# A change to a kernel

A Trainium2 kernel in Tile for eight cores. Each change is traced through the code before it is run; then its result is given, and at the end why.

## The inputs

From the reference program:

~~~python
kernel_name = 'mk_sandwich_d1_jaxref_r8_d6efd1'
_drawn_inputs = setup_float32
def setup_float32(seed: int=0):
    np.random.seed(seed)
    _w = jnp.asarray
    def _L0_attn_setup():
        import jax, jax.numpy as jnp
        import numpy as np
        K_FACTOR = 0.5
        key = jax.random.key(0)
        k1, k2, k3, k4 = jax.random.split(key, 4)
        B, S, H, I = (1, 256, 512, 1376)
        x = jax.random.normal(k1, (B, S, H), dtype=jnp.float32)
        w_gate = jax.random.normal(k2, (I, H), dtype=jnp.float32) * 0.02
        w_up = jax.random.normal(k3, (I, H), dtype=jnp.float32) * 0.02
        w_down = jax.random.normal(k4, (H, I), dtype=jnp.float32) * 0.02
        return {'x': x, 'w_gate': w_gate, 'w_up': w_up, 'w_down': w_down}
    _L0_attn_in = _L0_attn_setup()
    def _L0_ffn_setup():
        import jax, jax.numpy as jnp
        import numpy as np
        D = 512
        F = 1376
        B, S = (4, 256)
        key = jax.random.key(0)
        k_x, k_g, k_u, k_d = jax.random.split(key, 4)
        scale = 0.02
        return {'x': jax.random.normal(k_x, (B, S, D), dtype=jnp.float32), 'W_gate': jax.random.normal(k_g, (F, D), dtype=jnp.float32) * scale, 'W_up': jax.random.normal(k_u, (F, D), dtype=jnp.float32) * scale, 'W_down': jax.random.normal(k_d, (D, F), dtype=jnp.float32) * scale}
    _L0_ffn_in = _L0_ffn_setup()
    _d = {'L0_attn_x': _L0_attn_in['x'], 'L0_attn_w_gate': _L0_attn_in['w_gate'], 'L0_attn_w_up': _L0_attn_in['w_up'], 'L0_attn_w_down': _L0_attn_in['w_down'], 'L0_ffn_W_gate': _L0_ffn_in['W_gate'], 'L0_ffn_W_up': _L0_ffn_in['W_up'], 'L0_ffn_W_down': _L0_ffn_in['W_down']}
    _x0 = _d['L0_attn_x']
    _d['L0_attn_x'] = jax.random.normal(jax.random.fold_in(jax.random.key(0), 1), (4, 512, 512), dtype=_x0.dtype)
    del _x0
    return _d
def setup_float32(seed=0):
    import zlib
    import numpy as np
    out = dict(_drawn_inputs(seed))
    spreads = {}
    factors = {}
    for name, (base, spread) in spreads.items():
        noise = np.random.default_rng([zlib.crc32(name.encode()), seed]).standard_normal(out[name].shape)
        drawn = base * np.exp(spread * noise) if base else spread * noise
        out[name] = jnp.asarray(drawn.astype(out[name].dtype))
    for name, factor in factors.items():
        out[name] = (out[name] * factor).astype(out[name].dtype)
    return out
def setup_inputs():
    return {k: jnp.asarray(v).astype(jnp.bfloat16) for k, v in setup_float32(0).items()}
~~~

## The kernel

This version passes the check below.

~~~python
import concourse.bass as bass
from concourse import mybir
from concourse.masks import make_identity
from concourse.replica_groups import get_cc_xor_peer_info
AF = mybir.ActivationFunctionType
ALU = mybir.AluOpType
BF = mybir.dt.bfloat16
F32 = mybir.dt.float32
F16 = mybir.dt.float16
U16 = mybir.dt.uint16
I16 = mybir.dt.int16
H = 512
I = 1376
KEEP = I - I // 2
EPS = 1e-5
NSEG = 8
SEG = I // NSEG
WIN = 24
AIM = 10
GRID = 16384.0
T0 = 0.812 * GRID
G0 = GRID / 797.0
KAPPA = 20.0
BIG = 8388608.0
CHUNKS = [(0, 512), (512, 512), (1024, 352)]
IC = [(0, 96)] + [(96 + 128 * c, 128) for c in range(10)]
def input_shard_spec():
    return {"L0_attn_x": (("core_a", "core_b"), "hbm", None)}
def kernel(tc, ins, outs):
    nc = tc.nc
    x = ins["L0_attn_x"][:].flatten_outer_dims()
    out = outs[0][:].flatten_outer_dims()
    wg1, wu1, wd1 = ins["L0_attn_w_gate"], ins["L0_attn_w_up"], ins["L0_attn_w_down"]
    wg2, wu2, wd2 = ins["L0_ffn_W_gate"], ins["L0_ffn_W_up"], ins["L0_ffn_W_down"]
    with (
        tc.sbuf_pool(name="wts", bufs=1) as wp,
        tc.sbuf_pool(name="act", bufs=1) as ap,
        tc.sbuf_pool(name="small", bufs=1) as sp,
        tc.psum_pool(name="mm", bufs=6) as mm,
        tc.psum_pool(name="pt", bufs=2) as ptp,
    ):
        xs = []
        for t in range(2):
            xt = ap.tile([128, H], BF, name=f"x{t}")
            nc.sync.dma_start(out=xt[:], in_=x[t * 128:(t + 1) * 128, :])
            xs.append(xt)
        def load_up(w, name, chunks):
            wt = wp.tile([128, 4, I], BF, name=name)
            for c0, cn in chunks:
                nc.sync.dma_start_transpose(out=wt[:, :, c0:c0 + cn], in_=w[c0:c0 + cn, :])
            return wt
        def load_down(w, name):
            wt = wp.tile([128, 11, H], BF, name=name)
            nc.sync.dma_start_transpose(out=wt[:, 0:1, :], in_=w[:, 0:128])
            nc.sync.dma_start_transpose(out=wt[:, 1:11, :], in_=w[:, 96:I])
            return wt
        g1T = load_up(wg1, "g1T", CHUNKS)
        u1T = load_up(wu1, "u1T", CHUNKS)
        d1T = load_down(wd1, "d1T")
        g2T = load_up(wg2, "g2T", [(0, I)])
        u2T = load_up(wu2, "u2T", [(0, I)])
        d2T = load_down(wd2, "d2T")
        ident = sp.tile([128, 128], BF, name="ident")
        make_identity(nc, ident[:])
        ident16 = sp.tile([128, 128], F16, name="ident16")
        nc.vector.tensor_copy(out=ident16[:], in_=ident[:])
        nhalf = sp.tile([128, 1], F32, name="nhalf")
        nc.gpsimd.memset(nhalf[:], -0.5)
        nth0 = sp.tile([128, 1], F32, name="nth0")
        nc.gpsimd.memset(nth0[:], -T0)
        ones = sp.tile([128, 1], BF, name="ones")
        nc.gpsimd.memset(ones[:], 1.0)
        nmid = sp.tile([128, 1], F32, name="nmid")
        nc.gpsimd.memset(nmid[:], -32767.5)
        jidx = sp.tile([128, WIN], F32, name="jidx")
        nc.gpsimd.iota(jidx[:], pattern=[[-2, WIN]], base=-2, channel_multiplier=0,
                       allow_small_or_imprecise_dtypes=True)
        hT1 = []
        for t in range(2):
            hT = ap.tile([128, 11, 128], BF, name=f"hT{t}")
            hT1.append(hT)
        first = sp.tile([128, 1], F32, name="first")
        nc.scalar.activation(first[:], nhalf[:], AF.Silu)
        warm = mm.tile([128, 512], F32, name="ps")
        def keep_warm(n, src=None):
            src = ident[:] if src is None else src
            for _ in range(n):
                nc.tensor.matmul(warm[:, 0:src.shape[1]], ident[:], src, start=True, stop=True)
        def small(nm):
            return sp.tile([128, 1], F32, name=nm)
        made = {}
        def kept(pool, shape, dtype, name):
            if name not in made:
                made[name] = pool.tile(shape, dtype, name=name)
            return made[name]
        V, G, A, T = nc.vector, nc.gpsimd, nc.scalar, nc.tensor
        PERF = {mybir.EngineType.PE, mybir.EngineType.Activation, mybir.EngineType.DVE}
        HALF = [slice(0, 256), slice(256, 512)]
        def layer_stats(pss, st, nm, res):
            for g, ps in enumerate(pss):
                yield V.bn_stats(out=st[:, g, :], in_=ps)
            mv, rs, ve = [kept(sp, [128, n], F32, f"{k}{nm}") for k, n in (("mv", 2), ("rs", 1), ("ve", 1))]
            yield V.bn_aggr(out=mv[:], in_=st[:])
            yield V.tensor_scalar_add(ve[:], mv[:, 1:2], EPS)
            G.tensor_tensor(out=rs[:], in0=ve[:], in1=nhalf[:], op=ALU.pow)
            res.extend((mv, rs))
        def rstd(st, nm):
            mv, rs, ve = [kept(sp, [128, n], F32, f"{k}{nm}") for k, n in (("mv", 2), ("rs", 1), ("ve", 1))]
            V.bn_aggr(out=mv[:], in_=st[:])
            V.tensor_scalar_add(ve[:], mv[:, 1:2], EPS)
            G.tensor_tensor(out=rs[:], in0=ve[:], in1=nhalf[:], op=ALU.pow)
            return mv, rs
        def norm(src, mv, rs, nm):
            xn = kept(ap, [128, H], F16, f"xn{nm}")
            for f in HALF:
                V.tensor_scalar(out=xn[:, f], in0=src[:, f], scalar1=mv[:, 0:1], scalar2=rs[:],
                                op0=ALU.subtract, op1=ALU.mult)
            return xn
        def norm_T(xn, nm):
            xnT = kept(ap, [128, 4, 128], F16, f"xnT{nm}")
            tps = []
            for g in range(2):
                tp = ptp.tile([128, 4, 128], F16, name="pt")
                for k in range(2):
                    c = 2 * g + k
                    T.transpose(tp[:, k, :], xn[:, c * 128:(c + 1) * 128], ident16[:])
                tps.append(tp)
            A.copy(out=xnT[:, 0:2, :], in_=tps[0][:, 0:2, :])
            V.tensor_copy(out=xnT[:, 2:4, :], in_=tps[1][:, 0:2, :])
            return xnT
        s32 = [ap.tile([128, I], F32, name=f"s{t}") for t in range(2)]
        ab = [ap.tile([128, I], F32, name=f"abs{t}") for t in range(2)]
        key = [ap.tile([128, I], U16, name=f"key{t}") for t in range(2)]
        sm = [sp.tile([128, 2], F32, name=f"asum{t}") for t in range(2)]
        kap = [small(f"kap{t}") for t in range(2)]
        us = [ap.tile([128, I], F32, name=f"u{t}") for t in range(2)]
        su = [ap.tile([128, I], BF, name=f"su{t}") for t in range(2)]
        xnT, x1T = {}, {}
        def rows_mm(t, w, ci):
            c0, cn = CHUNKS[ci]
            ps = mm.tile([128, 512], F32, name="ps")
            for k in range(4):
                T.matmul(ps[:, :cn], xnT[t][:, k, :], w[:, k, c0:c0 + cn], start=(k == 0), stop=(k == 3))
            return ps[:, :cn]
        def cols(ci):
            return slice(CHUNKS[ci][0], CHUNKS[ci][0] + CHUNKS[ci][1])
        def gate(t, ci):
            ps = rows_mm(t, g1T, ci)
            A.activation(s32[t][:, cols(ci)], ps, AF.Silu)
        def abs_act(t, ci):
            A.activation(ab[t][:, cols(ci)], s32[t][:, cols(ci)], AF.Abs,
                         **({"accum_out": sm[t][:, ci:ci + 1]} if ci < 2 else {}))
        def abs_dve(t, ci):
            s = s32[t][:, cols(ci)]
            V.scalar_tensor_tensor(out=ab[t][:, cols(ci)], in0=s, scalar=-1.0, in1=s, op0=ALU.mult, op1=ALU.max,
                                   accum_out=sm[t][:, ci:ci + 1])
        def grid(t):
            tg, tm = small(f"tg{t}"), small(f"tm{t}")
            V.tensor_scalar(out=tg[:], in0=sm[t][:, 0:1], scalar1=sm[t][:, 1:2],
                            scalar2=1.0 / (GRID * 1024), op0=ALU.add, op1=ALU.mult)
            V.tensor_scalar_max(tm[:], tg[:], 1e-34)
            V.reciprocal(out=kap[t][:], in_=tm[:])
        def keys(eng, t, f):
            eng.tensor_scalar(out=key[t][:, f], in0=ab[t][:, f], scalar1=kap[t][:], scalar2=65535.0,
                              op0=ALU.mult, op1=ALU.min)
        def up_mm(t, ci):
            return rows_mm(t, u1T, ci)
        def up_out(t, ci, ps):
            A.copy(out=us[t][:, cols(ci)], in_=ps)
        def gated(t, ci):
            f = cols(ci)
            G.tensor_tensor(out=su[t][:, f], in0=us[t][:, f], in1=s32[t][:, f], op=ALU.mult)
        AK = float(AIM - KEEP)
        S = [dict(), dict()]
        both = {nm: sp.tile([128, 2], F32, name=nm) for nm in ("sg3", "off", "tau")}
        def sml(t, *names):
            for nm in names:
                S[t][nm] = both[nm][:, t:t + 1] if nm in both else small(f"{nm}_{t}")
            return [S[t][nm] for nm in names]
        def count_dve(t, th, init, p):
            junk = ap.tile([128, I], BF, name=f"junk{t}")
            (e,) = sml(t, f"e{p}")
            V.tensor_scalar(out=junk[:], in0=key[t][:], scalar1=th, scalar2=init,
                            op0=ALU.is_ge, op1=ALU.add, accum_out=e[:])
        def count_act(t, bias, p):
            junk = ap.tile([128, I], BF, name=f"junka{t}")
            (e,) = sml(t, f"sg{p}")
            if p < 3:
                A.activation(junk[:], ab[t][:], AF.Sign, bias=bias, scale=kap[t][:], accum_out=e[:])
            else:
                A.activation(junk[:], ys[t][:], AF.Sign, bias=bias, accum_out=e[:])
        def interleave(*gens):
            gens = list(gens)
            while gens:
                for g in list(gens):
                    if next(g, 0) == 0:
                        gens.remove(g)
        def step1(t):
            if t:
                e0, = sml(t, "e0")
                yield V.tensor_scalar(out=e0[:], in0=S[t]["sg0"][:], scalar1=0.5, scalar2=I / 2 + AK,
                                      op0=ALU.mult, op1=ALU.add)
            e0 = S[t]["e0"]
            k1, t1, nb1 = sml(t, "k1", "t1", "nb1")
            yield V.tensor_scalar(out=t1[:], in0=e0[:], scalar1=G0, scalar2=T0, op0=ALU.mult, op1=ALU.add)
            yield V.tensor_scalar(out=k1[:], in0=e0[:], scalar1=0.0, scalar2=-2 * KAPPA,
                                  op0=ALU.is_ge, op1=ALU.mult)
            if t:
                b1, cs1 = sml(t, "b1", "cs1")
                yield V.tensor_scalar_mul(b1[:], t1[:], -1.0)
            yield V.scalar_tensor_tensor(out=nb1[:], in0=k1[:], scalar=AK + KAPPA, in1=e0[:],
                                         op0=ALU.add, op1=ALU.subtract)
            if t:
                yield V.tensor_scalar_add(cs1[:], nb1[:], float(I / 2))
        def prep1(t):
            nb1, t1 = S[t]["nb1"], S[t]["t1"]
            gE0, nE0, nA1, B1, cE1 = sml(t, "gE0", "nE0", "nA1", "B1", "cE1")
            G.tensor_scalar(out=nE0[:], in0=nb1[:], scalar1=-AK, scalar2=None, op0=ALU.add)
            G.tensor_scalar(out=gE0[:], in0=nb1[:], scalar1=-G0, scalar2=G0 * AK, op0=ALU.mult, op1=ALU.add)
            G.tensor_tensor(out=nA1[:], in0=gE0[:], in1=nE0[:], op=ALU.mult)
            G.tensor_tensor(out=B1[:], in0=t1[:], in1=gE0[:], op=ALU.subtract)
            G.tensor_scalar(out=cE1[:], in0=nb1[:], scalar1=KAPPA, scalar2=None, op0=ALU.add)
        def step2(t):
            if t:
                e1, = sml(t, "e1")
                yield V.tensor_scalar(out=e1[:], in0=S[t]["sg1"][:], scalar1=0.5, scalar2=S[t]["cs1"][:],
                                      op0=ALU.mult, op1=ALU.add)
            e1, nE0, nA1, B1, cE1 = [S[t][k] for k in ("e1", "nE0", "nA1", "B1", "cE1")]
            rec1, k2, t2, nb2 = sml(t, "rec1", "k2", "t2", "nb2")
            yield V.reciprocal(out=rec1[:], in_=e1[:])
            yield V.tensor_scalar(out=k2[:], in0=e1[:], scalar1=nE0[:], scalar2=-2 * KAPPA,
                                  op0=ALU.is_ge, op1=ALU.mult)
            yield V.tensor_scalar(out=t2[:], in0=rec1[:], scalar1=nA1[:], scalar2=B1[:], op0=ALU.mult, op1=ALU.add)
            if t:
                b2, cs2 = sml(t, "b2", "cs2")
                yield V.tensor_scalar_mul(b2[:], t2[:], -1.0)
            yield V.scalar_tensor_tensor(out=nb2[:], in0=k2[:], scalar=cE1[:], in1=e1[:],
                                         op0=ALU.add, op1=ALU.subtract)
            if t:
                yield V.tensor_scalar_add(cs2[:], nb2[:], float(I / 2))
        def prep2(t):
            gE0, rec1, nb2, t2 = [S[t][k] for k in ("gE0", "rec1", "nb2", "t2")]
            ng1, E1, ngE1, nE1, A2, o2, o3 = sml(t, "ng1", "E1", "ngE1", "nE1", "A2", "o2", "o3")
            G.tensor_tensor(out=ng1[:], in0=gE0[:], in1=rec1[:], op=ALU.mult)
            G.tensor_scalar(out=E1[:], in0=nb2[:], scalar1=-1.0, scalar2=AK, op0=ALU.mult, op1=ALU.add)
            G.tensor_scalar(out=nE1[:], in0=nb2[:], scalar1=-AK, scalar2=None, op0=ALU.add)
            G.tensor_tensor(out=ngE1[:], in0=E1[:], in1=ng1[:], op=ALU.mult)
            G.tensor_tensor(out=A2[:], in0=ngE1[:], in1=nE1[:], op=ALU.mult)
            G.tensor_tensor(out=o2[:], in0=t2[:], in1=ngE1[:], op=ALU.add)
            G.tensor_scalar(out=o3[:], in0=o2[:], scalar1=-1.0, scalar2=32768.0 + (0.0 if t else BIG),
                            op0=ALU.mult, op1=ALU.add)
        def step3(t):
            if t:
                e2, = sml(t, "e2")
                yield V.tensor_scalar(out=e2[:], in0=S[t]["sg2"][:], scalar1=0.5, scalar2=S[t]["cs2"][:],
                                      op0=ALU.mult, op1=ALU.add)
            e2, A2, o3 = [S[t][k] for k in ("e2", "A2", "o3")]
            rec2, off = sml(t, "rec2", "off")
            if t == 0:
                S[t]["offb"] = off = small("offb")
            yield V.reciprocal(out=rec2[:], in_=e2[:])
            yield V.tensor_scalar(out=off[:], in0=rec2[:], scalar1=A2[:], scalar2=o3[:], op0=ALU.mult, op1=ALU.add)
        ys = [ap.tile([128, I], U16, name=f"y{t}") for t in range(2)]
        cand = [sp.tile([128, NSEG * 8], F32, name=f"cand{t}") for t in range(2)]
        rest = [sp.tile([128, NSEG * 8], F32, name=f"rest{t}") for t in range(2)]
        top = [sp.tile([128, WIN], F32, name=f"top{t}") for t in range(2)]
        def near(t):
            if t:
                V.tensor_scalar(out=ys[t][:], in0=ab[t][:], scalar1=kap[t][:], scalar2=S[t]["off"][:],
                                op0=ALU.mult, op1=ALU.add)
            else:
                V.tensor_scalar(out=ys[t][:], in0=key[t][:], scalar1=S[t]["offb"][:], scalar2=BIG,
                                op0=ALU.add, op1=ALU.subtract)
            count_act(t, nmid[:], 3)
        def seg(t, q):
            V.max(out=cand[t][:, q * 8:(q + 1) * 8], in_=ys[t][:].bitcast(I16)[:, q * SEG:(q + 1) * SEG])
        def best(t):
            left = cand[t]
            for r in range(WIN // 8):
                o = top[t][:, r * 8:(r + 1) * 8]
                yield V.max(out=o, in_=left[:])
                if r < WIN // 8 - 1:
                    src, left = left, rest[t]
                    yield V.match_replace(out=left[:], in_to_replace=o, in_values=src[:], imm_value=-40000.0)
        msk = [ap.tile([128, I], BF, name=f"msk{t}") for t in range(2)]
        def threshold(t):
            (tau,) = sml(t, "tau")
            jk = sp.tile([128, WIN], F32, name=f"jk{t}")
            V.scalar_tensor_tensor(out=jk[:], in0=jidx[:], scalar=S[t]["sg3"][:], in1=top[t][:],
                                   op0=ALU.is_equal, op1=ALU.mult, accum_out=tau[:])
        def mask(t):
            tau = S[t]["tau"]
            V.tensor_scalar(out=msk[t][:], in0=ys[t][:], scalar1=tau[:], scalar2=None, op0=ALU.is_ge)
        okr = sp.tile([128, 1], BF, name="okr")
        def settled():
            mx, c1, c2, c3, c4, c5, c6 = [sp.tile([128, 2], F32, name=f"chk{i}") for i in range(7)]
            sg, off, tau = [both[k] for k in ("sg3", "off", "tau")]
            for t in range(2):
                V.tensor_reduce(out=mx[:, t:t + 1], in_=cand[t][:].rearrange("p (q e) -> p q e", e=8)[:, :, 7],
                                axis=mybir.AxisListType.X, op=ALU.max)
            V.tensor_scalar(out=c1[:], in0=sg[:], scalar1=-2.0 * WIN - 0.5, scalar2=None, op0=ALU.is_ge)
            V.tensor_scalar(out=c2[:], in0=off[:], scalar1=32768.0 - 2048.0, scalar2=None, op0=ALU.is_le)
            V.tensor_tensor(out=c3[:], in0=mx[:], in1=tau[:], op=ALU.is_le)
            V.scalar_tensor_tensor(out=c4[:], in0=sg[:], scalar=-1.0, in1=c1[:], op0=ALU.is_le, op1=ALU.mult)
            V.scalar_tensor_tensor(out=c5[:], in0=off[:], scalar=32768.0 - 60000.0, in1=c2[:],
                                   op0=ALU.is_ge, op1=ALU.mult)
            V.tensor_tensor(out=c6[:], in0=c3[:], in1=c4[:], op=ALU.mult)
            V.tensor_tensor(out=c1[:], in0=c5[:], in1=c6[:], op=ALU.mult)
            V.tensor_tensor(out=okr[:], in0=c1[:, 0:1], in1=c1[:, 1:2], op=ALU.mult)
        def bisect(t):
            th, tn, c, g, b = [small(f"{nm}_{t}") for nm in ("rth", "rtn", "rc", "rg", "rb")]
            junk = ap.tile([128, I], BF, name=f"junkr{t}")
            def count(sign):
                if t:
                    A.activation(junk[:], ab[t][:], AF.Sign, bias=tn[:], accum_out=c[:])
                else:
                    V.tensor_scalar(out=junk[:], in0=ab[t][:], scalar1=tn[:], scalar2=0.0,
                                    op0=ALU.is_ge, op1=ALU.add, accum_out=c[:])
            enough = float(2 * KEEP - I) if t else float(KEEP)
            sign = -1.0 if t else 1.0
            V.memset(th[:], 2.0 ** -64)
            for k in range(6, -1, -1):
                f = 2.0 ** (1 << k)
                V.tensor_scalar(out=tn[:], in0=th[:], scalar1=sign * f, scalar2=None, op0=ALU.mult)
                yield count(sign)
                V.tensor_scalar(out=g[:], in0=c[:], scalar1=enough, scalar2=f - 1.0, op0=ALU.is_ge, op1=ALU.mult)
                V.scalar_tensor_tensor(out=th[:], in0=g[:], scalar=1.0, in1=th[:], op0=ALU.add, op1=ALU.mult)
            V.tensor_copy(out=b[:], in_=th[:])
            for k in range(1, 14):
                V.scalar_tensor_tensor(out=tn[:], in0=b[:], scalar=2.0 ** -k, in1=th[:], op0=ALU.mult, op1=ALU.add)
                if t:
                    V.tensor_scalar(out=tn[:], in0=tn[:], scalar1=-1.0, scalar2=None, op0=ALU.mult)
                yield count(sign)
                V.tensor_scalar(out=g[:], in0=c[:], scalar1=enough, scalar2=2.0 ** -k, op0=ALU.is_ge, op1=ALU.mult)
                V.scalar_tensor_tensor(out=th[:], in0=b[:], scalar=g[:], in1=th[:], op0=ALU.mult, op1=ALU.add)
            V.scalar_tensor_tensor(out=hs[t][:], in0=ab[t][:], scalar=th[:], in1=su[t][:],
                                   op0=ALU.is_ge, op1=ALU.mult)
        GROUPS = [(0, 4), (4, 4), (8, 3)]
        hs = [ap.tile([128, I], BF, name=f"h{t}") for t in range(2)]
        def hcols(gi):
            b0, n = GROUPS[gi]
            return slice(IC[b0][0], IC[b0 + n - 1][0] + IC[b0 + n - 1][1])
        def hidden(eng, t, gi):
            f = hcols(gi)
            eng.tensor_tensor(out=hs[t][:, f], in0=msk[t][:, f], in1=su[t][:, f], op=ALU.mult)
        def hidden_T(t, gi, spare=True):
            b0, m = GROUPS[gi]
            if gi < 2 or not spare:
                tp = ptp.tile([128, 4, 128], BF, name="pt")
            else:
                tp = mm.tile([128, 512], F32, name="ps")[:].bitcast(BF)[:, 0:512].rearrange("p (c r) -> p c r", r=128)
            for c in range(b0, b0 + m):
                i0 = IC[c][0]
                T.transpose(tp[:, c - b0, :], hs[t][:, i0:i0 + 128], ident[:])
            A.copy(out=hT1[t][:, b0:b0 + m, :], in_=tp[:, 0:m, :])
        def down_mm(hT, w, cs, ps, f):
            for c in cs:
                n = IC[c][1]
                T.matmul(ps[:, 0:256], hT[:n, c, :], w[:n, c, f], start=(c == 0), stop=(c == 10))
        def half_bank():
            return ptp.tile([128, 4, 128], BF, name="pt")[:].rearrange("p c r -> p (c r)").bitcast(F32)
        def down(hT, w, g, ps=None):
            ps = mm.tile([128, 512], F32, name="ps") if ps is None else ps
            down_mm(hT, w, range(11), ps, HALF[g])
            return ps[:, 0:256]
        stb = [sp.tile([128, 2, 6], F32, name=f"stb{t}") for t in range(2)]
        stc = [sp.tile([128, 2, 6], F32, name=f"stc{t}") for t in range(2)]
        std = [sp.tile([128, 2, 6], F32, name=f"std{t}") for t in range(2)]
        vs = [ap.tile([128, H], F32, name=f"v{t}") for t in range(2)]
        x1 = [ap.tile([128, H], F32, name=f"x1_{t}") for t in range(2)]
        nmr = [small(f"nmr{t}") for t in range(2)]
        def residual(t, pss, rs):
            for g, f in enumerate(HALF):
                yield V.scalar_tensor_tensor(out=vs[t][:, f], in0=pss[g], scalar=rs[:], in1=xs[t][:, f],
                                             op0=ALU.mult, op1=ALU.add)
            for g, f in enumerate(HALF):
                yield V.bn_stats(out=stc[t][:, g, :], in_=vs[t][:, f])
        def shift(t, mv, rs):
            m = kept(sp, [128, 1], F32, f"mrs{t}")
            G.tensor_tensor(out=m[:], in0=mv[:, 0:1], in1=rs[:], op=ALU.mult)
            return G.tensor_scalar(out=nmr[t][:], in0=m[:], scalar1=-1.0, scalar2=None, op0=ALU.mult)
        def unshift(t):
            A.activation(x1[t][:], vs[t][:], AF.Identity, bias=nmr[t][:])
        hT2 = [ap.tile([128, 11, 128], BF, name=f"h2T{t}") for t in range(2)]
        tiles = []
        def ffn2(t, gi, between=None, into=None):
            b0, m = GROUPS[gi]
            if into is None:
                into = [mm.tile([128, 512], F32, name="ps") for _ in range(2)]
                into.append(ap.tile([128, 512], BF, name="sl", bufs=3))
                tiles[:] = into
            pg, pu, sl = into
            for pp, w in ((pg, g2T), (pu, u2T)):
                for c in range(b0, b0 + m):
                    i0 = IC[c][0]
                    for k in range(4):
                        T.matmul(pp[:, (c - b0) * 128:(c - b0 + 1) * 128], w[:, k, i0:i0 + 128],
                                 x1T[t][:, k, :], start=(k == 0), stop=(k == 3))
                if w is g2T and between:
                    between()
            f = slice(0, m * 128)
            A.activation(sl[:, f], pg[:, f], AF.Silu)
            def mult():
                V.tensor_tensor(out=hT2[t][:, b0:b0 + m, :], in0=pu[:, f].rearrange("p (c r) -> p c r", r=128),
                                in1=sl[:, f].rearrange("p (c r) -> p c r", r=128), op=ALU.mult)
            return mult
        def finish(t, pss):
            mv, rs = rstd(std[t], f"d{t}")
            d = ap.tile([128, H], F32, name=f"d{t}")
            ob = ap.tile([128, H], BF, name=f"ob{t}")
            for g, f in enumerate(HALF):
                V.tensor_scalar(out=d[:, f], in0=pss[g], scalar1=mv[:, 0:1], scalar2=None, op0=ALU.subtract)
            for g, f in enumerate(HALF):
                V.scalar_tensor_tensor(out=ob[:, f], in0=d[:, f], scalar=rs[:], in1=x1[t][:, f],
                                       op0=ALU.mult, op1=ALU.add)
            return ob
        every = [ap.tile([128, 8, H], BF, name=f"every{t}") for t in range(2)]
        PIECES = [[(slice(0, 128), f) for f in HALF],
                  [(slice(p, p + 64), f) for f in HALF for p in (0, 64)]]
        def arrived(cc, t):
            return cc.sems[2 * t:2 * t + len(PIECES[t])]
        def send(cc, t, ob):
            for arm in tc.SwitchCoreId([mybir.EngineType.Pool], n=128):
                r = arm.logical % 8
                peer = get_cc_xor_peer_info(arm.logical, r, node_id_4=arm.node_id_4)
                for (p, f), sem in zip(PIECES[t], arrived(cc, t)):
                    cc.remote_dma(every[t][p, r, f], ob[p, f], remote_sem=sem, pid=peer.peer_pid,
                                  routing_id=peer.peer_routing_id, dma_engine_mask=peer.peer_dma_mask)
                if r == 0:
                    for (p, f), sem in zip(PIECES[t], arrived(cc, t)):
                        n = sum(get_cc_xor_peer_info(arm.logical + k, k, node_id_4=arm.node_id_4)
                                .peer_dma_mask.bit_count() for k in range(8))
                        cc.wait_inc(sem, n, acquire=[every[t][p, :, f]])
        def store(t):
            for p, f in PIECES[t]:
                nc.sync.dma_start(out=out.rearrange("(r t p) f -> t p r f", t=2, p=128)[t, p, :, f],
                                  in_=every[t][p, :, f])
        with tc.manual_schedule(engines=PERF | {mybir.EngineType.Pool}):
            keep_warm(76, ident[:, 0:64])
            ln = []
            for t in range(2):
                st = sp.tile([128, 1, 6], F32, name=f"sta{t}")
                if t == 0:
                    V.bn_stats(out=st[:, 0, :], in_=xs[t][:])
                    ln.append(rstd(st, f"a{t}"))
                else:
                    V.bn_stats(out=st[:, 0, :], in_=xs[t][:])
                    xnA = norm(xs[0], *ln[0], "a0")
                    ln.append(rstd(st, f"a{t}"))
            for t in range(2):
                G.memset(every[t][:].bitcast(F32), 0.0)
            xnT[0] = norm_T(xnA, "a0")
            xnB = norm(xs[1], *ln[1], "a1")
            gate(0, 0)
            xnT[1] = norm_T(xnB, "a1")
            abs_dve(0, 0)
            gate(0, 1)
            abs_dve(0, 1)
            gate(1, 0)
            gate(0, 2)
            abs_act(0, 2)
            grid(0)
            keys(V, 0, slice(0, 1024))
            gate(1, 1)
            keys(V, 0, slice(1024, I))
            abs_act(1, 0)
            abs_act(1, 1)
            gate(1, 2)
            abs_act(1, 2)
            count_dve(0, T0, AK, 0)
            upA = [up_mm(0, ci) for ci in range(3)]
            upB = [up_mm(1, ci) for ci in range(3)]
            interleave(step1(0))
            prep1(0)
            count_dve(0, S[0]["t1"][:], S[0]["nb1"][:], 1)
            grid(1)
            count_act(1, nth0[:], 0)
            for ci in range(3):
                up_out(0, ci, upA[ci])
            keep_warm(17, g1T[:, 0, 0:512])
            interleave(step2(0))
            prep2(0)
            count_dve(0, S[0]["t2"][:], S[0]["nb2"][:], 2)
            interleave(step3(0), step1(1))
            count_act(1, S[1]["b1"][:], 1)
            near(0)
            gated(0, 0)
            G.tensor_scalar(out=S[0]["off"][:], in0=S[0]["offb"][:], scalar1=-BIG, scalar2=None, op0=ALU.add)
            prep1(1)
            gated(0, 1)
            for q in range(NSEG):
                seg(0, q)
            for ci in range(2):
                up_out(1, ci, upB[ci])
            interleave(best(0), step2(1))
            count_act(1, S[1]["b2"][:], 2)
            up_out(1, 2, upB[2])
            gated(0, 2)
            prep2(1)
            threshold(0)
            mask(0)
            hidden(G, 0, 2)
            for ci in range(3):
                gated(1, ci)
            st3 = step3(1)
            hidden(V, 0, 0)
            next(st3)
            hidden(V, 0, 1)
            interleave(st3)
            for gi in range(3):
                hidden_T(0, gi)
            near(1)
            psA = [down(hT1[0], d1T, g) for g in range(2)]
            keep_warm(15, g1T[:, 0, 0:512])
            for q in range(NSEG):
                seg(1, q)
            stA = []
            interleave(best(1), layer_stats(psA, stb[0], "b0", stA))
            mvA, rsA = stA
            shift(0, mvA, rsA)
            threshold(1)
            mask(1)
            hidden(G, 1, 2)
            for gi in (0, 1):
                hidden(V, 1, gi)
            for gi in range(3):
                hidden_T(1, gi)
            interleave(residual(0, psA, rsA))
            mv2A, rs2A = rstd(stc[0], "c0")
            xnA = norm(vs[0], mv2A, rs2A, "c0")
            unshift(0)
            psB = [down(hT1[1], d1T, 0)]
            x1T[0] = norm_T(xnA, "c0")
            psB.append(down(hT1[1], d1T, 1))
            settled()
            rows_ok = half_bank()
            T.matmul(rows_ok[0:1, 0:1], ones[:], okr[:], start=True, stop=True)
            n_ok = sp.tile([1, 1], mybir.dt.int32, name="n_ok")
            mA = [ffn2(0, 0)]
            V.bn_stats(out=stb[1][:, 0, :], in_=psB[0])
            V.bn_stats(out=stb[1][:, 1, :], in_=psB[1])
            V.tensor_copy(out=n_ok[:], in_=rows_ok[0:1, 0:1])
            mvB, rsB = rstd(stb[1], "b1")
            with tc.If(nc.values_load(n_ok[0:1, 0:1], engines=[*PERF, mybir.EngineType.Pool]) < 128):
                interleave(bisect(0), bisect(1))
                for t in range(2):
                    for gi in range(3):
                        hidden_T(t, gi, False)
                psA = [down(hT1[0], d1T, g, half_bank()) for g in range(2)]
                st = []
                interleave(layer_stats(psA, stb[0], "b0", st))
                shift(0, *st)
                interleave(residual(0, psA, st[1]))
                unshift(0)
                norm(vs[0], *rstd(stc[0], "c0"), "c0")
                norm_T(xnA, "c0")
                for g in range(2):
                    down(hT1[1], d1T, g, psB[g])
                interleave(layer_stats(psB, stb[1], "b1", st))
                ffn2(0, 0, into=list(tiles))
            interleave(residual(1, psB, rsB))
            mv2B, rs2B = rstd(stc[1], "c1")
            mA[0]()
            last = shift(1, mvB, rsB)
            xnB = norm(vs[1], mv2B, rs2B, "c1")
            mA.append(ffn2(0, 1))
            mA[1]()
            mA.append(ffn2(0, 2, lambda: x1T.update({1: norm_T(xnB, "c1")})))
            mA[2]()
            unshift(1)
            mB = [ffn2(1, 0)]
            mB[0]()
        tc.hold_ready_signals([list(range(8))], last.ins)
        with tc.collective(replica_groups=[list(range(8))], shared_outs=[e[:] for e in every], sems=6) as cc:
            with tc.manual_schedule(engines=PERF):
                psA = []
                for g in range(2):
                    psA.append(down(hT2[0], d2T, g))
                    V.bn_stats(out=std[0][:, g, :], in_=psA[g])
                obA = finish(0, psA)
                mB.append(ffn2(1, 1))
                mB[1]()
                mB.append(ffn2(1, 2))
                mB[2]()
                send(cc, 0, obA)
                store(0)
                pss = [mm.tile([128, 512], F32, name="ps") for _ in range(2)]
                for cs in (range(8), range(8, 11)):
                    for g, f in enumerate(HALF):
                        down_mm(hT2[1], d2T, cs, pss[g], f)
                psB = [ps[:, 0:256] for ps in pss]
                for g in range(2):
                    V.bn_stats(out=std[1][:, g, :], in_=psB[g])
                obB = finish(1, psB)
                send(cc, 1, obB)
        store(1)
~~~

## The check

Each version is built for the chip and then run in the instruction-level simulator with its race detector on. The run must end, and the outputs must be finite and agree with the reference within bounds. A version can fail by a data race, a semaphore race, a deadlock, NaN or inf, wrong values, a read of memory that it has not written, or a refusal by the build. The simulator fills memory that was never written with NaN and refuses most reads of bytes that still belong to an earlier tile. Tile gives a tile its slot at its first write; tiles of one tag take their slots in the order in which the code first writes them, while other ready work may be reordered; a deadlock over slots is found when the kernel is built.

## Change 1, to the kernel above

~~~diff
--- before.py
+++ after.py
@@ -107,8 +107,7 @@
         def rstd(st, nm):
             mv, rs, ve = [kept(sp, [128, n], F32, f"{k}{nm}") for k, n in (("mv", 2), ("rs", 1), ("ve", 1))]
             V.bn_aggr(out=mv[:], in_=st[:])
-            V.tensor_scalar_add(ve[:], mv[:, 1:2], EPS)
-            G.tensor_tensor(out=rs[:], in0=ve[:], in1=nhalf[:], op=ALU.pow)
+            G.scalar_tensor_tensor(out=rs[:], in0=mv[:, 1:2], scalar=EPS, in1=nhalf[:], op0=ALU.add, op1=ALU.pow)
             return mv, rs
         def norm(src, mv, rs, nm):
             xn = kept(ap, [128, H], F16, f"xn{nm}")
~~~

### Trace

1. The diff has one hunk, in `rstd`. Two lines go: `V.tensor_scalar_add(ve[:], mv[:, 1:2], EPS)` and `G.tensor_tensor(out=rs[:], in0=ve[:], in1=nhalf[:], op=ALU.pow)`. One comes: `G.scalar_tensor_tensor(out=rs[:], in0=mv[:, 1:2], scalar=EPS, in1=nhalf[:], op0=ALU.add, op1=ALU.pow)`. It touches SBUF tiles `mv{nm}` [128,2], `rs{nm}` [128,1], `nhalf` [128,1], and leaves `ve{nm}` [128,1] allocated by `kept`. No PSUM bank, tag or hand-placed semaphore changes.

2. Arithmetic. The old pair gives (var + 1e-5), then that to the power -0.5. The new form gives (in0 op0 scalar) op1 in1 = (var + EPS) pow nhalf, the same operand order as `V.scalar_tensor_tensor(... in0=k1, scalar=AK + KAPPA, in1=e0, op0=add, op1=subtract)` uses. `nhalf` holds -0.5 from `G.memset(nhalf[:], -0.5)`. All tiles are F32, so the intermediate has no narrower rounding. The values agree.

3. Shapes and memory. `mv[:, 1:2]` is [128,1] at byte offset 4 of a row, a multiple of 4; `nhalf[:]` and `rs[:]` are [128,1]. All three are SBUF, so the PSUM ban on GpSimd is not touched. Every operand starts at partition 0.

4. Is the instruction legal on GpSimd? In the printed kernel, every `scalar_tensor_tensor` runs on `V`: `abs_dve`, `step1`, `step2`, `threshold`, `settled`, `bisect`, `residual`, `finish`. `G` runs `tensor_tensor`, `tensor_scalar`, `memset` and `iota`. `G` has already run `ALU.pow` through `tensor_tensor`, and two-op `tensor_scalar` with mult then add in `prep1`, so the operations separately are available there. The Trainium skill's GPSIMD page describes a software dispatch: each Q7 finds the entry for an opcode in a function-pointer table. An opcode with no entry for Pool has nothing to run. The page names `tensor_tensor`, `iota`, `memset`, `tensor_copy` and partition reductions as its operations; it does not list a scalar-tensor-tensor form, and does not exclude it. The Vector page of the Trainium skill names `scalar_tensor_tensor` among the instructions whose SBUF starts the back end compares, again without saying which engines take it. This point stays unresolved by the printed lines: a refusal by the build is possible, and nothing else in the code decides it.

5. Who writes `mv` before the read? `V.bn_aggr(out=mv[:], in_=st[:])` writes both columns; the new G instruction reads column 1. The producer is on DVE and the consumer on Pool, so the edge is cross-engine. Formerly it was DVE `ve` to Pool. Tile derives a read-after-write dependency from tile access, and `manual_schedule` fixes order while tile tracking still sets waits, as `shift` already relies on when G reads `mv[:, 0:1]`. The edge is covered.

6. Is there a write-after-read hazard on `mv`? The names are a0, a1, c0, b1, c1, d0, d1. `c0` is called twice, in the main line and inside `tc.If`. The second `bn_aggr` overwrites `mvc0` after the first G read; that is a DVE write after a Pool read, tracked by tile. `b0` uses `layer_stats`, unchanged. Between those calls `norm` has waited for `rs`, which comes from the same G instruction, so the read has finished by then.

7. Does leaving `ve` unwritten matter? `kept(sp, ...)` makes the tile for names a0, a1, c0, b1, c1, d0, d1 and no instruction writes or reads it. A slot comes at the first write, so none is taken, and no reader can meet NaN. `veb0` is still written in `layer_stats`. `kept` returns the same object on a second call, harmless.

8. Order on Pool. In the prologue, `rstd` for a0 and a1 place one G instruction each, before the two `G.memset(every...)`, as before. In the tail, `finish` runs with `engines=PERF`, without Pool in the manual set; the G instruction depends on `mv` and on `nhalf`, which was written long before, and `ob` waits on `rs` before `send`. One DVE instruction fewer per call makes no cycle.

9. Weighing. Values, data order, slots and alignment close. The remaining fault is step 4: the fused opcode is new to Pool in this kernel, and a refusal would come at build, ahead of any run. The riskiest new access, the Pool read of `mv[:, 1:2]`, is closed by the tracked edge from `bn_aggr`. The forecast leans to a pass only slightly, with refusal as the rival.

Verdict before the run: it passes the check (chance of passing: 53 in 100).

### Result

The version was refused by the build.

~~~text
ValueError: I-283: Engine Pool is invalid for TensorScalarPtr instruction. Must be DVE. A scalar_tensor_tensor runs only on the Vector engine (DVE), and the compiler refuses the program. Use nc.vector.scalar_tensor_tensor
~~~

## Trying a fix

Step 4 left this open: the message's TensorScalarPtr on Engine Pool is the added `G.scalar_tensor_tensor` in `rstd`, a form that must be on DVE. The repair needs a form Pool takes; two-op `tensor_scalar`, as in `prep1`, keeps one Pool instruction and no Vector add.

~~~diff
--- before.py
+++ after.py
@@ -106,7 +106,7 @@
             res.extend((mv, rs))
         def rstd(st, nm):
-            mv, rs, ve = [kept(sp, [128, n], F32, f"{k}{nm}") for k, n in (("mv", 2), ("rs", 1), ("ve", 1))]
+            mv, rs = [kept(sp, [128, n], F32, f"{k}{nm}") for k, n in (("mv", 2), ("rs", 1))]
             V.bn_aggr(out=mv[:], in_=st[:])
-            G.scalar_tensor_tensor(out=rs[:], in0=mv[:, 1:2], scalar=EPS, in1=nhalf[:], op0=ALU.add, op1=ALU.pow)
+            G.tensor_scalar(out=rs[:], in0=mv[:, 1:2], scalar1=EPS, scalar2=-0.5, op0=ALU.add, op1=ALU.pow)
             return mv, rs
         def norm(src, mv, rs, nm):
~~~

`tensor_scalar` with two immediate operands already runs on `G`, and (variance + EPS) to the power -0.5 is the same value that `nhalf` gave. Dropping the unused `ve` from `rstd` leaves `veb1` to be made by `layer_stats` inside the `If`, where it is also written and read. The open risk is `ALU.pow` as the second operation of that form, since the kernel shows it on Pool only through `tensor_tensor`. A pass is the more likely outcome. Chance of passing: 84 in 100.

The patched version was refused by the build.

~~~text
AssertionError: tensor_scalar on nc.gpsimd: op0=add and op1=pow must each be one of bypass, add, subtract, mult, max, min, is_equal, is_gt, is_ge, is_le, is_lt, the Pool engine's TENSOR_SCALAR op set (neuron-cc: NCC_IXCG966 "Instruction engine check failed (Pool)"; a bit-vector op pair is a Vector-engine-only form there, NCC_IBIR766). not_equal and the bit-vector ops run on nc.vector.tensor_scalar; divide, pow, mod and abs_max on neither engine's tensor_scalar
~~~

### A second try, on top of the first

The first fault is gone: no `scalar_tensor_tensor` is left on Pool. The first try's cause was right, but its patch fell short. It wrote `G.tensor_scalar(... op0=ALU.add, op1=ALU.pow)`, and the new message keeps `pow` out of the Pool engine's TENSOR_SCALAR op set and off both engines' `tensor_scalar`. `prep1` showed only mult with add there. The passing kernel raises to a power only through `G.tensor_tensor` with `nhalf` as the second tensor. The addition of EPS and the power therefore cannot share one `tensor_scalar`. The repair has to split them again while keeping Vector free of the addition and letting Pool read `mv[:, 1:2]` directly. An `add` with `scalar2=None` on `G`, as `prep1` writes `nE0`, gives `ve`, and the original `tensor_tensor` then gives `rs`.

~~~diff
--- before.py
+++ after.py
@@ -106,7 +106,8 @@
             res.extend((mv, rs))
         def rstd(st, nm):
-            mv, rs = [kept(sp, [128, n], F32, f"{k}{nm}") for k, n in (("mv", 2), ("rs", 1))]
+            mv, rs, ve = [kept(sp, [128, n], F32, f"{k}{nm}") for k, n in (("mv", 2), ("rs", 1), ("ve", 1))]
             V.bn_aggr(out=mv[:], in_=st[:])
-            G.tensor_scalar(out=rs[:], in0=mv[:, 1:2], scalar1=EPS, scalar2=-0.5, op0=ALU.add, op1=ALU.pow)
+            G.tensor_scalar(out=ve[:], in0=mv[:, 1:2], scalar1=EPS, scalar2=None, op0=ALU.add)
+            G.tensor_tensor(out=rs[:], in0=ve[:], in1=nhalf[:], op=ALU.pow)
             return mv, rs
         def norm(src, mv, rs, nm):
~~~

Both Pool forms now stand elsewhere in the passing kernel, and `add` is in the list that the message prints. The values are those of the original pair. `ve` is again written before it is read, its edge now Pool to Pool and tracked by Tile, and the SBUF tiles match the passing version. The remaining risk is the changed order: one more Pool instruction per call, also in `finish`, where Pool is not scheduled by hand. It closes no cycle, so a pass is expected. Chance of passing: 95 in 100.

The patched version passed the check.

The run confirms that the build takes both Pool forms and that the values hold under the simulator's check; the patched version was not run on a chip. The patch cures the fault for the check. It gives up the single fused instruction, since `rstd` again writes `ve` and Pool has two instructions per call, but it keeps the add off Vector and the direct Pool read of `mv[:, 1:2]`. The first try rightly looked for a form that Pool takes, but two-op `tensor_scalar` is not one for this pair: Pool takes that form with other ops, not with `pow`.

## Why change 1 failed

The rule that decides the case comes from the build's message: a `scalar_tensor_tensor` belongs to the Vector engine alone, and the binding `V, G, A, T = nc.vector, nc.gpsimd, nc.scalar, nc.tensor` puts a `G` instruction on Pool. Shapes, dtypes, memories and the add-then-pow arithmetic play no part.

The first try met a second rule, about ops within a form. Pool runs `pow` through `tensor_tensor`, but its `tensor_scalar` has its own list of ops, which holds `add` and not `pow`. Moving the fused pair to Vector's `tensor_scalar` would not have helped, since that form has no `pow` there either.

Before the change both rules were kept: the add was a Vector `tensor_scalar_add`, and Pool raised to the power with `tensor_tensor`, taking the exponent from the tile `nhalf`. The patched version keeps them too, with the add as a one-op `tensor_scalar` on Pool.

On a chip. The build refuses this version, so no program exists and nothing reaches a chip.

The trace in hindsight. Step 4 reached the right place and left it open: "This point stays unresolved by the printed lines". It had noted that every `scalar_tensor_tensor` in the kernel before the change runs on `V`, and that `G` carries the add and the pow only in separate instructions. That the two ops are available on Pool separately does not support a fused form: which forms an engine has, and which ops each form takes, are two further questions. The first try answered the first and fell to the second. Step 9 weighed the open point as slightly less likely than a pass.

The printed code held a hint rather than proof: in `prep1` and `prep2`, Pool work that mixes a scalar and two tensors is split into `G.tensor_scalar` and `G.tensor_tensor`, while `step1` and `step2` use the fused form on `V`.

Step 5's "The edge is covered" was not run in the failing version, because the build ended first. The patched version has the same kind of edge, a Pool read of `mv[:, 1:2]` after `bn_aggr`, and it passed. Step 7's case of a `ve` that `rstd` leaves unwritten was never run, since the patched version writes it.

Step 7 is also wrong about one name: inside `tc.If`, `interleave(layer_stats(psB, stb[1], "b1", st))` still writes and then reads `veb1`, so that tile does take a slot. Step 6 likewise names only `b0` for `layer_stats` and misses that this call rewrites `mvb1` and `rsb1`. Neither slip bears on the refusal.

To carry over. When a change gives an engine an instruction form, or an op within a form, that the code does not already run there, check first that the engine takes that instruction form at all, and then that the form takes each op there: `scalar_tensor_tensor` is limited to DVE, and `pow` on Pool passes in `tensor_tensor` but is refused in `tensor_scalar`.
